# A change to a kernel

A Trainium2 kernel in raw Bass. Each change is traced through the code before it is run; then its result is given, and at the end why.

## The inputs

From the reference program:

~~~python
kernel_name = 'mk_gnn_ffn_d2_gnn_r32_59a282'
~~~

The reference program's inputs, by name, type and shape:

~~~text
x: float32 [3125, 256]
src: int32 [53125]
dst: int32 [53125]
L0_gnn_Wq: float32 [256, 256]
L0_gnn_bq: float32 [256]
L0_gnn_Wk: float32 [256, 256]
L0_gnn_bk: float32 [256]
L0_gnn_Wv: float32 [256, 256]
L0_gnn_bv: float32 [256]
L0_ffn_W_fx: float32 [256, 512]
L0_ffn_b_fx: float32 [512]
L0_ffn_W_x: float32 [256, 512]
L0_ffn_b_x: float32 [512]
L0_ffn_W_slice: float32 [64, 64]
L0_ffn_b_slice: float32 [64]
L0_ffn_W_q: float32 [64, 64]
L0_ffn_W_k: float32 [64, 64]
L0_ffn_W_v: float32 [64, 64]
L0_ffn_W_out: float32 [512, 256]
L0_ffn_b_out: float32 [256]
L0_ffn_temperature: float32 [1, 8, 1, 1]
L1_gnn_Wq: float32 [2, 256, 256]
L1_gnn_Wk: float32 [2, 256, 256]
L1_gnn_Wv: float32 [2, 256, 256]
L1_gnn_Wo: float32 [2, 256, 256]
L1_gnn_ln_g: float32 [2, 256]
L1_gnn_ln_b: float32 [2, 256]
L1_gnn_w1: float32 [256, 1024]
L1_gnn_b1: float32 [1024]
L1_gnn_w2: float32 [1024, 256]
L1_gnn_b2: float32 [256]
L1_ffn_W_gat: float32 [256, 16]
L1_ffn_att_src: float32 [4, 4]
L1_ffn_att_dst: float32 [4, 4]
L1_ffn_b_gat: float32 [16]
L1_ffn_ln_gamma: float32 [16]
L1_ffn_ln_beta: float32 [16]
L1_ffn_W1: float32 [4, 256, 512]
L1_ffn_b1: float32 [4, 512]
L1_ffn_W2: float32 [4, 512, 256]
L1_ffn_b2: float32 [4, 256]
L1_ffn_edge_index: int32 [2, 32768]
~~~

## The kernel

This version passes the check below. Parts that the changes do not touch are left out, as marked.

~~~python
from contextlib import ExitStack
import numpy as np
import concourse.bass as bass
from concourse import mybir
F32 = mybir.dt.float32
F16 = mybir.dt.float16
I32 = mybir.dt.int32
ALU = mybir.AluOpType
ACT = mybir.ActivationFunctionType
AX = mybir.AxisListType
N = 3125
P = 125
T = N // P
D = 256
KD = D // 128
G = 5
GT = T // G
GN = GT * P
SPLIT = ((0, 3 * P), (3 * P, GN))
NN = N * N
CELLS = 128 * N * T
LOWER = 1024.0
# ... lines 23 to 31 stand in the diff
    with nc.Block() as block:
        @block.sync
        def _(sp):
            for ph in phases:
                if "sync" in ph:
                    ph["sync"](sp)
        @block.scalar
        def _(act):
# ... lines 40 to 58 left out
def wait_from(eng, sem, value):
    if not (isinstance(value, int) and value <= 0):
        eng.wait_ge(sem, value)
# ... lines 62 to 65 left out
def wait_apart(eng, sem, value, passed):
    eng.wait_ge(sem, value)
    eng.sem_inc(passed, 1)
class Chip:
    def __init__(self, nc, ctx):
        self.nc, self.ctx, self.sems = nc, ctx, []
    def sem(self, name):
        self.sems.append(self.nc.alloc_semaphore(name))
        return self.sems[-1]
# ... lines 75 to 78 left out
def sb(nc, ctx, name, shape, dt=F32):
    return ctx.enter_context(nc.sbuf_tensor(name, shape, dt))
def ps(nc, ctx, name, shape):
    return ctx.enter_context(nc.psum_tensor(name, shape, F32))
def rows(ap, n):
    return ap.rearrange("(o n) -> o n", o=1).to_broadcast([n, ap.shape[0]])
def setup_phase(c, ident, ones, fold):
    zeroed, made = c.sem("zeroed"), c.sem("made")
    def gpsimd(pool):
        pool.memset(ident[:, :], 0.0).then_inc(zeroed, 1)
        pool.memset(fold[:, :], 0.0).then_inc(zeroed, 1)
        pool.memset(ones[:, :], 1.0).then_inc(zeroed, 1)
        pool.wait_ge(zeroed, 3)
        pool.affine_select(out=ident[:, :], in_=ident[:, :], compare_op=ALU.not_equal, fill=1.0, base=0,
                           pattern=[[-1, 128]], channel_multiplier=1).then_inc(made, 1)
        for q in range(4):
            pool.wait_ge(made, q + 1)
            pool.affine_select(out=fold[:, :], in_=fold[:, :], compare_op=ALU.not_equal, fill=1.0,
                               base=-32 * q, pattern=[[-1, 32]], channel_multiplier=1).then_inc(made, 1)
    return dict(gpsimd=gpsimd)
COLS = 6
def clear_phase(c, mats, zero, ident, diag_of):
    zset, looped = c.sem("zset"), c.sem("looped")
    cleared = [c.sem(f"cleared{i}") for i in range(len(mats))]
    def vector(dve):
        dve.memset(zero[:, :], 0.0).then_inc(zset, 1)
    def sync(sp):
        sp.wait_ge(zset, 1)
        for i, m in enumerate(mats):
# ... lines 108 to 110 left out
            if m is diag_of:
                sp.wait_ge(cleared[i], 16 * T)
                w = m[0:NN, :].rearrange("(r n) o -> r (n o)", n=N)
                for t in range(T):
                    sp.dma_start(w[t * P:(t + 1) * P, t * P:(t + 1) * P], ident[0:P, 0:P]).then_inc(looped, 16)
        sp.wait_ge(looped, 16 * T)
    return dict(vector=vector, sync=sync), cleared
# ... lines 118 to 136 left out
    def gpsimd(pool):
        pool.iota(spare[:, :], pattern=[[0, 1]], base=NN, channel_multiplier=1,
                  allow_small_or_imprecise_dtypes=True).then_inc(spared, 1)
        pool.memset(weight[:, :], 1.0).then_inc(spared, 1)
        pool.wait_ge(spared, 2)
        pool.affine_select(out=weight[:, :], in_=weight[:, :], compare_op=ALU.is_ge, fill=1.0 + LOWER, base=0,
                           pattern=[[1, lanes]], channel_multiplier=-1).then_inc(weighed, 1)
# ... lines 144 to 184 left out
    return dict(sync=sync, gpsimd=gpsimd, vector=vector, tensor=tensor), chosen
# ... lines 186 to 192 left out
    def gpsimd(pool):
        for clear in cleared:
            pool.wait_ge(clear, 16 * T)
        def turn(i):
            for u in range(COLS):
                if chosen is not None and u == 0:
                    pool.wait_ge(chosen, 3 * i + 3)
                pool.tensor_copy(slot_idx[:, u:u + 1], idx_all[0:lanes, bass.ds(i * COLS + u, 1)]).then_inc(staged, 1)
                pool.tensor_copy(slot_val[:, u:u + 1], val_all[0:lanes, bass.ds(i * COLS + u, 1)]).then_inc(staged, 1)
                wait_from(pool, landed[u % M], 16 * (COLS // M * i + u // M))
                wait_apart(pool, staged, 2 * COLS * i + 2 * (u + 1), passed)
                pool.indirect_dma_start(mats[u % M], bass.IndirectOffsetOnAxis(ap=slot_idx[:, u:u + 1], axis=0),
                                        slot_val[:, u:u + 1], None, compute_op=ALU.add).then_inc(landed[u % M], 16)
        peeled(pool, turns, turn)
        for m in range(M):
            pool.wait_ge(landed[m], 16 * turns * COLS // M)
    return dict(gpsimd=gpsimd)
# ... lines 210 to 231 left out
    def gpsimd(pool):
        if M == 2:
            for t in range(T):
                b = t % 2
                pool.wait_ge(loaded[b], 32 * (t // 2 + 1))
                pool.tensor_tensor(cnt[:, b, 0, :], cnt[:, b, 0, :], cnt[:, b, 1, :], ALU.add).then_inc(summed, 1)
# ... lines 238 to 258 left out
    return dict(sync=sync, gpsimd=gpsimd, vector=vector, scalar=scalar)
def norm_phase(nc, c, ctx, tag, x, h, scratch, gamma=None, beta=None):
    st = sb(nc, ctx, f"stats{tag}", [P, 3, T])
    gb = sb(nc, ctx, f"gb{tag}", [P, 2, D]) if gamma is not None else None
    done, sq, root, gin = (c.sem(f"{v}{tag}") for v in ("ln", "ln_sq", "ln_root", "ln_gb"))
# ... lines 264 to 297 left out
    return dict(sync=sync, vector=vector, scalar=scalar)
def transpose_group(pe, hs, bank, ident, ready, free, turned):
    for k in range(KD):
        for s, (lo, hi) in enumerate(SPLIT):
# ... lines 302 to 305 left out
def project_phase(nc, c, ctx, tag, h, w_dst, w_src, w_val, biases, scale, feat, v, ident, bank):
# ... lines 307 to 312 left out
    part = sb(nc, ctx, f"part{tag}", [128, 4, 2, GN], F16)
    (win, staged, turned, ht_ok, q_mm, v_mm, q_full, q_high, q_low, v_out, kept, bcol_ok) = (
        c.sem(f"{x}{tag}") for x in ("p_w", "p_stage", "p_turn", "p_ht", "p_q", "p_v", "p_full", "p_high", "p_low",
# ... lines 316 to 318 left out
    def sync(sp):
# ... lines 320 to 326 left out
        def group(g):
            for q in range(4):
                sp.wait_ge(q_low, 4 * g + q + 1)
                sp.wait_ge(q_high, 4 * g + q + 1)
                for hl in range(2):
                    sp.dma_start(feat[q // 2][hl][(q % 2) * 128:(q % 2 + 1) * 128, bass.ds(g * GN, GN)],
                                 part[:, q, hl, :]).then_inc(kept, 16)
        peeled(sp, G, group)
        sp.wait_ge(kept, 16 * 8 * G)
    def gpsimd(pool):
        def group(g):
            wait_from(pool, turned, 4 * g)
            for j in range(GT):
                pool.tensor_copy(hs[:, j, :], h[:, bass.ds(g * GT + j, 1), :].rearrange("p o n -> p (o n)")).then_inc(staged, 1)
        peeled(pool, G, group)
# ... lines 342 to 367 left out
    def scalar(act):
        if biases:
            act.wait_ge(win, 16 * nw)
            act.mul(bcol[:, 0, :], bcol[:, 0, :], scale).then_inc(bcol_ok, 1)
            act.wait_ge(bcol_ok, 1)
        def group(g):
            wait_from(act, v_mm, GT * g)
            for k in range(KD):
                for s, (lo, hi) in enumerate(SPLIT):
                    act.wait_ge(turned, 4 * g + 2 * k + s + 1)
                    act.copy(ht[:, k, lo:hi], bank[2 * k + s][:, 0:hi - lo]).then_inc(ht_ok, 1)
            for q in range(4):
                for s, (lo, hi) in enumerate(SPLIT):
# ... lines 381 to 383 left out
                    src = bank[4 + 2 * (q % 2) + s][:, 0:hi - lo]
                    sc = scale if q < 2 else 1.0
                    act.activation(full[:, q % 2, lo:hi], src, ACT.Identity, scale=sc,
                                   bias=bcol[:, q // 2, q % 2:q % 2 + 1] if biases else 0.0).then_inc(q_full, 1)
        peeled(act, G, group)
    def vector(dve):
        if biases:
            dve.wait_ge(win, 16 * nw)
        def group(g):
            for q in range(4):
# ... lines 394 to 396 left out
                dve.tensor_copy(part[:, q, 0, :], full[:, q % 2, :]).then_inc(q_high, 1)
                dve.wait_ge(q_high, 4 * g + q + 1)
                dve.tensor_tensor(part[:, q, 1, :], full[:, q % 2, :], part[:, q, 0, :], ALU.subtract).then_inc(q_low, 1)
            for j in range(GT):
                dve.wait_ge(v_mm, GT * g + j + 1)
                out = v[0:P, bass.ds(g * GT + j, 1), :].rearrange("p o n -> p (o n)")
                if biases:
                    dve.tensor_tensor(out, bank[vbank[j]][0:P, 0:D], brow[:, :], ALU.add).then_inc(v_out, 1)
                else:
# ... lines 406 to 416 stand in the diff
    PT = sb(nc, ctx, f"PT{tag}", [P, 3, 4 * P])
# ... lines 418 to 433 stand in the diff
        fd = [f.rearrange("(h d) n -> d h n", d=32) for f in feat[0]]
        fs = [f.rearrange("(h d) n -> d h n", d=32) for f in feat[1]]
# ... lines 436 to 451 stand in the diff
            sp.dma_start(wo[:, :, :], w_out.rearrange("(k p) n -> p k n", p=128)).then_inc(a_in, 16)
        if dot:
            for r in range(4):
# ... lines 455 to 717 stand in the diff
        pool.tensor_copy(hs[:, j, :], h[:, bass.ds(g * GT + j, 1), :].rearrange("p o n -> p (o n)")).then_inc(staged, 1)
def turned_out(act, g, ht, bank, turned, ht_ok):
    for k in range(KD):
        for s, (lo, hi) in enumerate(SPLIT):
            act.wait_ge(turned, 4 * g + 2 * k + s + 1)
            act.copy(ht[:, k, lo:hi], bank[2 * k + s][:, 0:hi - lo]).then_inc(ht_ok, 1)
def ffn_phase(nc, c, ctx, tag, h, x, w1, b1, w2, b2, func, experts, hidden, gate, ident, bank):
    E, M = experts, hidden // 128
    w1s = sb(nc, ctx, f"w1{tag}", [128, KD, E, hidden])
# ... lines 727 to 733 left out
    (win, staged, turned, ht_ok, up_mm, up_out, down_mm, down_b, down_out) = (
        c.sem(f"{v}{tag}") for v in ("f_w", "f_stage", "f_turn", "f_ht", "f_up", "f_mid", "f_down", "f_plus", "f_x"))
# ... lines 736 to 743 left out
    def gpsimd(pool):
        def group(g):
            stage_rows(pool, g, h, hs, turned, staged)
        peeled(pool, G, group)
# ... lines 748 to 778 left out
    def scalar(act):
        act.wait_ge(win, 64 * E)
        def group(g):
            wait_from(act, up_mm, U * E * g)
            turned_out(act, g, ht, bank, turned, ht_ok)
            for e in range(E):
                wait_from(act, down_mm, GT * (E * g + e))
                for m in range(M):
                    for s, (lo, hi) in enumerate(SPLIT):
                        act.wait_ge(up_mm, U * (E * g + e) + 2 * m + s + 1)
                        act.activation(mid[:, m, lo:hi], bank[(2 * m + s) % 4][:, 0:hi - lo], func,
                                       bias=b1s[:, e, m:m + 1]).then_inc(up_out, 1)
        peeled(act, G, group)
    def vector(dve):
        dve.wait_ge(win, 64 * E)
        def group(g):
            for e in range(E):
                for j in range(GT):
                    i = e * GT + j
                    n = E * GT * g + i
                    row = x[0:P, bass.ds(g * GT + j, 1), :].rearrange("p o n -> p (o n)")
                    dve.wait_ge(down_mm, n + 1)
                    dve.tensor_tensor(plus[:, i % 2, :], bank[4 + i % 4][0:P, 0:D], b2s[:, e, :], ALU.add).then_inc(down_b, 1)
                    dve.wait_ge(down_b, n + 1)
                    if gate is None:
                        dve.tensor_tensor(row, row, plus[:, i % 2, :], ALU.add).then_inc(down_out, 1)
# ... lines 805 to 811 left out
    return dict(sync=sync, gpsimd=gpsimd, tensor=tensor, scalar=scalar, vector=vector)
SH, SG = 8, 64
SI = SH * SG
SM = SI // 128
def slice_phase(nc, c, ctx, tag, h, a, swt, token, norm, ident, ones, bank):
# ... lines 817 to 846 left out
    def gpsimd(pool):
        pool.memset(wsl[:, :], 0.0).then_inc(wz, 1)
        def group(g):
            stage_rows(pool, g, h, hs, turned, staged)
        peeled(pool, G, group)
# ... lines 852 to 902 left out
    def scalar(act):
        act.wait_ge(win, 16 * 15)
        def group(g):
# ... lines 906 to 908 left out
            for m in range(SM):
                for s, (lo, hi) in enumerate(SPLIT):
                    n = 2 * m + s
                    act.wait_ge(xm_mm, 8 * g + n + 1)
                    act.activation(xm[:, m, lo:hi], bank[n % 4][:, 0:hi - lo], ACT.Identity,
                                   bias=bx[:, m:m + 1]).then_inc(xm_out, 1)
# ... lines 915 to 925 left out
    def vector(dve):
        def heads(ap):
# ... lines 928 to 972 left out
    return dict(sync=sync, gpsimd=gpsimd, tensor=tensor, scalar=scalar, vector=vector)
def token_phase(nc, c, ctx, a, token, norm, mix, ident, bank):
    block = sb(nc, ctx, "block", [128, SM, 128])
    w3 = sb(nc, ctx, "w3", [128, 3, 128])
    wo = sb(nc, ctx, "wo_s", [128, SM, D])
# ... lines 978 to 993 left out
    def gpsimd(pool):
        pool.memset(w3[:, :, :], 0.0).then_inc(wz, 1)
        pool.memset(block[:, :, :], 0.0).then_inc(wz, 1)
# ... lines 997 to 1005 left out
        for lo, hi in halves:
# ... lines 1007 to 1019 left out
        for lo, hi in halves:
# ... lines 1021 to 1029 left out
        for lo, hi in halves:
# ... lines 1031 to 1066 left out
    return dict(sync=sync, gpsimd=gpsimd, tensor=tensor, scalar=scalar, vector=vector)
def spread_phase(nc, c, ctx, a, swt, mix, x, bank):
    part = sb(nc, ctx, "part_s", [128, SM, GN])
# ... lines 1070 to 1074 left out
    def gpsimd(pool):
        def group(g):
            wait_from(pool, mm_ok, GT * g)
            for m in range(SM):
                pool.tensor_copy(part[:, m, :], swt[:, m, bass.ds(g * GN, GN)]).then_inc(staged, 1)
        peeled(pool, G, group)
# ... lines 1081 to 1089 left out
    def vector(dve):
        dve.wait_ge(win, 16)
        def group(g):
            for j in range(GT):
                n = GT * g + j
                row = x[0:P, bass.ds(n, 1), :].rearrange("p o n -> p (o n)")
# ... lines 1096 to 1101 left out
    return dict(sync=sync, gpsimd=gpsimd, tensor=tensor, vector=vector)
RH, RE = 4, 4
RF = RH * RE
def router_phase(nc, c, ctx, h, a, vpad, nas, nad, nad5, ident, bank):
# ... lines 1106 to 1120 left out
    def gpsimd(pool):
        pool.wait_ge(prep, 1)
        for hd in range(RH):
            pool.affine_select(out=spread[:, hd, :], in_=spread[:, hd, :], compare_op=ALU.is_ge, fill=0.0,
                               base=-RE * hd, pattern=[[0, 128]], channel_multiplier=1).then_inc(masked, 1)
            pool.wait_ge(masked, 2 * hd + 1)
            pool.affine_select(out=spread[:, hd, :], in_=spread[:, hd, :], compare_op=ALU.is_ge, fill=0.0,
                               base=RE * hd + RE - 1, pattern=[[0, 128]], channel_multiplier=-1).then_inc(masked, 1)
        def group(g):
            stage_rows(pool, g, h, hs, turned, staged)
        peeled(pool, G, group)
# ... lines 1132 to 1157 left out
    def scalar(act):
        def group(g):
# ... lines 1160 to 1165 left out
            for hd in range(RH):
                for s, (lo, hi) in enumerate(SPLIT):
                    n = 2 * hd + s
                    act.wait_ge(row_mm, 2 * RH * g + n + 1)
                    act.copy(nas[:, hd, bass.ds(g * GN + lo, hi - lo)], bank[n % 4][:, 0:hi - lo]).then_inc(row_out, 1)
        peeled(act, G, group)
    def vector(dve):
        dve.wait_ge(win, 48)
        dve.tensor_scalar(spread[:, :, :].rearrange("p h n -> p (h n)"), asrc[:, 0:1].to_broadcast([RF, RH * 128]), -1.0,
                          None, ALU.mult).then_inc(prep, 1)
# ... lines 1176 to 1185 left out
        for hd in range(RH):
            dve.tensor_tensor(p3[:, :, hd, :], vpad[:, :, hd, 0:RE],
                              adst[:, hd * RE:(hd + 1) * RE].unsqueeze(1).to_broadcast([P, T, RE]), ALU.mult).then_inc(fin, 1)
        dve.wait_ge(fin, 1 + RH)
        dve.tensor_reduce(nad[:, :], prod[:, :].rearrange("p (n e) -> p n e", e=RE), AX.X, ALU.add, negate=True).then_inc(fin, 1)
        dve.wait_ge(fin, 2 + RH)
        dve.tensor_scalar(nad5[:, :], nad[:, :], 0.2, None, ALU.mult).then_inc(fin, 1)
    return dict(sync=sync, gpsimd=gpsimd, tensor=tensor, scalar=scalar, vector=vector)
def gate_phase(nc, c, ctx, a, agg, gate):
# ... lines 1195 to 1200 left out
    more = sb(nc, ctx, "more_g", [P, T])
    win, step, act_ok = c.sem("g_win"), c.sem("g_step"), c.sem("g_act")
# ... lines 1203 to 1205 left out
    def vector(dve):
# ... lines 1207 to 1211 left out
        def row(i):
# ... lines 1213 to 1231 left out
        for e in range(RE):
            first = True
            for j in range(RE):
# ... lines 1235 to 1237 left out
                if first:
                    then(dve.tensor_tensor(rank[:, :, e], s[:, :, j], s[:, :, e], op))
                    first = False
# ... lines 1241 to 1248 left out
        then(dve.tensor_reduce(st[:, 0, :], ex[:, :, :], AX.X, ALU.add))
        then(dve.reciprocal(st[:, 1, :], st[:, 0, :]))
        then(dve.tensor_tensor(gate[:, :].rearrange("p (t e) -> p t e", t=T), ex[:, :, :], col(1, RE), ALU.mult))
    def scalar(act):
        act.wait_ge(step, 7)
        act.activation(st[:, 2, :], st[:, 1, :], ACT.Sqrt).then_inc(act_ok, 1)
        act.wait_ge(step, 13 + RE * (1 + 2 * (RE - 2)) + 3)
        act.activation(ex[:, :, :], s[:, :, :], ACT.Exp).then_inc(act_ok, 1)
    return dict(sync=sync, vector=vector, scalar=scalar)
def program(nc, a, out, stop=99):
# ... lines 1259 to 1267 stand in the diff
        X = sb(nc, ctx, "X", [P, T, D])
        col1, col2 = len_cols(a["src"], P), len_cols2(a["L1_ffn_edge_index"], 128)
        wide1, wide2 = -(-col1 // COLS) * COLS, -(-col2 // COLS) * COLS
        idx1 = sb(nc, ctx, "idx1", [P, wide1], I32)
        val1 = sb(nc, ctx, "val1", [P, wide1])
        idx2 = sb(nc, ctx, "idx2", [128, wide2], I32)
        val2 = sb(nc, ctx, "val2", [128, wide2])
        mats = [nc.dram_tensor(f"count{i}", [CELLS, 1], F32, kind="Internal").ap() for i in range(3)]
        feat = [[nc.dram_tensor(f"feat{s}{p}", [D, N], F16, kind="Internal").ap() for p in range(2)] for s in range(2)]
        x_in = c.sem("x_in")
        def load_x(sp):
            sp.dma_start(X[:, :, :], a["x"].rearrange("(t p) d -> p t d", p=P)).then_inc(x_in, 16)
            sp.wait_ge(x_in, 16)
        run_block(nc, c, setup_phase(c, ident, ones, fold), dict(sync=load_x))
        if stop <= 0:
            return store(nc, c, X, out)
        with ExitStack() as g:
            zero = sb(nc, g, "zero", [128, N])
            clear, cleared = clear_phase(c, mats, zero, ident, mats[2])
            with ExitStack() as e:
# ... lines 1288 to 1291 left out
                run_block(nc, c, dict(sync=e1["sync"]), dict(sync=e2["sync"]), clear,
                          dict(gpsimd=e1["gpsimd"]), dict(gpsimd=e2["gpsimd"]),
                          dict(tensor=e1["tensor"], vector=e1["vector"]),
                          dict(tensor=e2["tensor"], vector=e2["vector"]), sc1)
        with ExitStack() as e:
            run_block(nc, c, bias_phase(nc, c, e, "_m", mats[0:2], mats[0]))
        def graph_layer(tag, H, w, biases, scale, resid, w_out, add_eps, side=None):
            with ExitStack() as g:
                V = sb(nc, g, f"values_{tag}", [P, T, D])
                with ExitStack() as e:
                    if H is None:
                        H = sb(nc, e, f"H{tag}", [P, T, D])
                        run_block(nc, c, norm_phase(nc, c, e, tag, resid, H, V))
# ... lines 1305 to 1311 stand in the diff
                    (a["L0_gnn_bk"], a["L0_gnn_bq"], a["L0_gnn_bv"]), -32 ** -0.5, X, None, None,
                    lambda e: [scatter_phase(nc, c, e, "_g", mats[2:3], 128, col2, idx2, val2, (), None)])
        if stop <= 3:
            return store(nc, c, X, out)
        with ExitStack() as g:
            swt = sb(nc, g, "swt", [128, SM, N])
            mix = sb(nc, g, "mix", [128, SM, D])
# ... lines 1319 to 1349 left out
        with ExitStack() as g:
            gate = sb(nc, g, "gate", [P, T * RE])
            agg = sb(nc, g, "agg_r", [P, T, RF])
            with ExitStack() as e:
                run_block(nc, c, bias_phase(nc, c, e, "_g", mats[2:3], mats[2]))
            with ExitStack() as e:
                vpad = sb(nc, e, "vpad", [P, T, RH, 32])
                nas = sb(nc, e, "nas", [128, RH, N])
                nad = sb(nc, e, "nad", [P, T * RH])
                nad5 = sb(nc, e, "nad5", [P, T * RH])
                with ExitStack() as f:
                    H = sb(nc, f, "H2", [P, T, D])
                    with ExitStack() as f2:
                        run_block(nc, c, norm_phase(nc, c, f2, "r", X, H, sb(nc, f2, "scr_r", [P, T, D])))
                    run_block(nc, c, router_phase(nc, c, f, H, a, vpad, nas, nad, nad5, ident, bank))
# ... lines 1365 to 1371 stand in the diff
                H = sb(nc, e, "H3", [P, T, D])
                with ExitStack() as f:
                    run_block(nc, c, norm_phase(nc, c, f, "x", X, H, sb(nc, f, "scr_x", [P, T, D])))
                run_block(nc, c, ffn_phase(nc, c, e, "_x", H, X, a["L1_ffn_W1"], a["L1_ffn_b1"], a["L1_ffn_W2"],
                                        a["L1_ffn_b2"], ACT.Gelu, RE, 512, gate, ident, bank))
        store(nc, c, X, out)
def len_cols(v, lanes):
# ... lines 1379 to 1381 left out
def store(nc, c, X, out):
    done = c.sem("done")
    def sync(sp):
        sp.dma_start(out.rearrange("(t p) d -> p t d", p=P), X[:, :, :]).then_inc(done, 16)
        sp.wait_ge(done, 16)
    run_block(nc, c, dict(sync=sync))
# ... lines 1388 to 1402 left out
~~~

## The check

Each version is built for the chip and then run in the instruction-level simulator with its race detector on. The run must end, and the outputs must be finite and agree with the reference within bounds. A version can fail by a data race, a semaphore race, a deadlock, NaN or inf, wrong values, a read of memory that it has not written, or a refusal by the build. The simulator fills memory that was never written with NaN and refuses most reads of bytes that still belong to an earlier tile. The race detector takes semaphore waits and drains, with what follows from them, as order. Queue order serves between TensorE's matmuls and transposes, except in the row-tile case below; on another engine it does not order a compute instruction's write after an earlier compute instruction's read, whatever the distance. It also counts as data races, when nothing orders them, two engines on one PSUM bank and 32-partition quadrant, reads included; two matmuls from different row tiles of one tiling mode into one bank and quadrant; and two Pool instructions in which different Q7 cores both read or both write the same 16 partitions, the cores being counted from each operand's start partition. A wait on an engine's compute instruction covers its earlier compute instructions. Most reads of SBUF or PSUM bytes last written under another tensor's name are refused, padding included.

## Change 1, to the kernel above

~~~diff
--- before.py
+++ after.py
@@ -23,9 +23,13 @@
 FAR = 1e30
 EMPTY = 1e20
 LN_EPS = 1e-5
-CHUNKS = ((0, 1000), (1000, 2000), (2000, 3000), (3000, N))
 GROUPS = tuple(tuple(range(4 * j, min(4 * j + 4, T))) for j in range(7))
+GROUP_COLS = tuple((4 * P * j, min(4 * P * (j + 1), N)) for j in range(7))
 LAST = len(GROUPS) - 1
+BIAS_COLS = ((0, 1000), (1000, 2000), (2000, 3000), (3000, N))
+EXP_COLS = ((0, 1000), (1000, 2000), (2000, N))
+EXP_NEED = {0: 0, 2: 1, 4: 2}
+EXP_AT = (0, 2, 4)
 ON_ACT = (0, 2, 4, 5, 6)
 ON_DVE = (1, 3)
 def run_block(nc, c, *phases):
@@ -406,11 +410,13 @@
                     dve.tensor_copy(out, bank[vbank[j]][0:P, 0:D]).then_inc(v_out, 1)
         peeled(dve, G, group)
     return dict(sync=sync, gpsimd=gpsimd, tensor=tensor, scalar=scalar, vector=vector)
-def attention_phase(nc, c, ctx, tag, heads, width, feat, gat, bias, v, resid, w_out, add_eps, ident, fold, bank, pairs):
+def attention_phase(nc, c, ctx, tag, heads, width, feat, gat, bias, v, resid, w_out, add_eps, ident, fold, bank):
     H = heads
     dot = feat is not None
-    NC = len(CHUNKS) if dot else 1
-    s_bank, t_bank, o_bank = bank[0:4], bank[4:6], bank[6:8]
+    pieces = GROUP_COLS if dot else EXP_COLS
+    NC = len(pieces)
+    NE = len(EXP_COLS)
+    s_bank, t_bank, o_bank = bank[0:3], bank[3:6], bank[6:8]
     slots = 4
     S = sb(nc, ctx, f"S{tag}", [P, slots, N])
     B = sb(nc, ctx, f"B{tag}", [P, N])
@@ -418,16 +424,20 @@
     PTL = sb(nc, ctx, f"PTL{tag}", [P, 2, P])
     O4 = sb(nc, ctx, f"O4{tag}", [128, 2, P])
     low = sb(nc, ctx, f"low{tag}", [P, H, NC])
-    z = sb(nc, ctx, f"z{tag}", [P, H])
-    rz = sb(nc, ctx, f"rz{tag}", [P, 2, H])
+    least = sb(nc, ctx, f"least{tag}", [P, H])
+    z = sb(nc, ctx, f"z{tag}", [P, H, NE])
+    rz = sb(nc, ctx, f"rz{tag}", [P, 3, H])
     agg = sb(nc, ctx, f"agg{tag}", [P, H * width])
-    names = ("a_in", "a_dA", "a_dB", "a_qk", "a_min", "a_exp", "a_turn", "a_evA", "a_evD", "a_pv", "a_o", "a_fold",
-             "a_small", "a_fin", "a_aggT", "a_aggC", "a_wo", "a_res", "a_t", "a_passed")
-    (a_in, d_a, d_b, s_qk, s_min, s_exp, s_turn, s_evA, s_evD, s_pv, s_o, s_fold, s_small, s_fin, s_aggT, s_aggC,
-     s_wo, s_res, s_t, s_passed) = (c.sem(f"{x}{tag}") for x in names)
-    b_in = [c.sem(f"a_b{i}{tag}") for i in range(len(CHUNKS))]
+    names = ("a_in", "a_dA", "a_dB", "a_qk", "a_red", "a_least", "a_exp", "a_turn", "a_evA", "a_evD", "a_pv", "a_o",
+             "a_fold", "a_small", "a_fin", "a_aggT", "a_aggC", "a_wo", "a_res", "a_fifth", "a_sum", "a_row", "a_passed")
+    (a_in, d_a, d_b, s_qk, s_red, s_least, s_exp, s_turn, s_evA, s_evD, s_pv, s_o,
+     s_fold, s_small, s_fin, s_aggT, s_aggC, s_wo, s_res, s_fifth, s_sum, s_row, s_passed) = (
+        c.sem(f"{x}{tag}") for x in names)
+    b_in = [c.sem(f"a_b{i}{tag}") for i in range(len(BIAS_COLS))]
     biasv = bias[0:NN, :].rearrange("(t p n) o -> t p (n o)", p=P, n=N)
     HH = H // 2
+    b_free = (2, 4, 6, 7) if dot else (1, 2, 3, 3)
+    b_need = {0: (0,), 2: (1,), 4: (2,), 6: (3,)} if dot else {0: (0,), 1: (1,), 2: (2, 3)}
     if dot:
         A = sb(nc, ctx, f"A{tag}", [128, H, N], F16)
         Dt = sb(nc, ctx, f"Dt{tag}", [128, H, P], F16)
@@ -436,16 +446,21 @@
     else:
         nas, nad5, nad = gat
         T5 = sb(nc, ctx, f"T5{tag}", [P, 2, N])
+        row5 = sb(nc, ctx, f"row5{tag}", [P, H])
     if w_out is not None:
         wo = sb(nc, ctx, f"wo{tag}", [128, KD, D])
         aggT = sb(nc, ctx, f"aggT{tag}", [128, KD, P])
+    def before(t, h, n=1):
+        return (t, h - n) if h >= n else (t - 1, h - n + H)
+    def behind(t, h, n):
+        return (t, h + n) if h + n < H else (t + 1, h + n - H)
     def dst_half(sp, t, half):
         for r in range(4):
             with nc.allow_non_contiguous_dma(reason="125 float16 of a row"):
                 sp.dma_start(Dt[32 * r:32 * r + 32, half * HH:(half + 1) * HH, :],
                              fd[r // 2][:, half * HH:(half + 1) * HH, bass.ds(t * P, P)]).then_inc((d_a, d_b)[half], 16)
-    def bias_chunk(sp, t, i):
-        lo, hi = CHUNKS[i]
+    def bias_part(sp, t, i):
+        lo, hi = BIAS_COLS[i]
         sp.dma_start(B[:, lo:hi], biasv[t][:, lo:hi]).then_inc(b_in[i], 16)
     def sync(sp):
         if w_out is not None:
@@ -455,263 +470,282 @@
                 sp.dma_start(A[32 * r:32 * r + 32, :, :], fs[r % 2]).then_inc(a_in, 16)
             for half in range(2):
                 dst_half(sp, 0, half)
-        for i in range(len(CHUNKS)):
-            bias_chunk(sp, 0, i)
+        for i in range(len(BIAS_COLS)):
+            bias_part(sp, 0, i)
         with sp.Fori(0, T - 1) as t:
             if dot:
                 for half in range(2):
                     sp.wait_ge(s_qk, NC * (H * t + (half + 1) * HH))
                     dst_half(sp, t + 1, half)
-            for i in range(len(CHUNKS)):
-                sp.wait_ge(s_min, NC * (H * t + H - 1) + min(i, NC - 1) + 1)
-                bias_chunk(sp, t + 1, i)
+            for i in range(len(BIAS_COLS)):
+                sp.wait_ge(s_red, NC * (H * t + H - 1) + b_free[i])
+                bias_part(sp, t + 1, i)
     def tensor(pe):
-        pe.wait_ge(a_in, 16 * ((4 if dot else 0) + (w_out is not None))) if dot or w_out is not None else None
-        def scores(t, h, i, skip):
+        if dot or w_out is not None:
+            pe.wait_ge(a_in, 16 * ((4 if dot else 0) + (w_out is not None)))
+        def scores(t, h, j, first=False):
             if not dot:
                 return
             k = H * t + h
-            if i == 0 and h == 0:
+            if j == 0 and h == 0:
                 pe.wait_ge(d_a, 64 * (t + 1))
-            if i == 0 and h == HH:
+            if j == 0 and h == HH:
                 pe.wait_ge(d_b, 64 * (t + 1))
-            if not skip:
-                pe.wait_ge(s_min, NC * k + i - 1)
-            lo, hi = CHUNKS[i]
-            for b, x in enumerate(range(lo, hi, 500)):
-                n = min(500, hi - x)
-                mm = pe.matmul(s_bank[2 * (i % 2) + b][0:P, 0:n], Dt[:, h, :], A[:, h, x:x + n], start=True, stop=True)
-            mm.then_inc(s_qk, 1)
+            if j >= 3:
+                pe.wait_ge(s_red, NC * k + j - 2)
+            elif not first:
+                pe.wait_ge(s_red, NC * (k - 1) + (LAST, 4, 5)[j] + 1)
+            lo, hi = GROUP_COLS[j]
+            pe.matmul(s_bank[j % 3][0:P, 0:hi - lo], Dt[:, h, :], A[:, h, lo:hi], start=True,
+                      stop=True).then_inc(s_qk, 1)
+        def copied(t, h, j):
+            k = H * t + h
+            if j in ON_ACT:
+                pe.wait_ge(s_evA, len(ON_ACT) * k + ON_ACT.index(j) + 1)
+            else:
+                pe.wait_ge(s_evD, len(ON_DVE) * k + ON_DVE.index(j) + 1)
         def turn(t, h, j, first):
             k = H * t + h
-            if j == 0:
-                pe.wait_ge(s_exp, k + 1)
-            if j < 2:
-                if not first:
-                    pe.wait_ge(s_evA, 5 * (k - 1) + ON_ACT.index(5 + j) + 1)
-            elif j - 2 in ON_ACT:
-                pe.wait_ge(s_evA, 5 * k + ON_ACT.index(j - 2) + 1)
-            else:
-                pe.wait_ge(s_evD, 2 * k + ON_DVE.index(j - 2) + 1)
+            if j in EXP_NEED:
+                pe.wait_ge(s_exp, NE * k + EXP_NEED[j] + 1)
+            if j >= 3:
+                copied(t, h, j - 3)
+            elif not first:
+                copied(*before(t, h), (LAST, 4, 5)[j])
             for i, s in enumerate(GROUPS[j]):
-                mm = pe.transpose(t_bank[(h + j) % 2][0:P, i * P:(i + 1) * P], S[0:P, h % slots, s * P:(s + 1) * P], ident[0:P, 0:P])
+                mm = pe.transpose(t_bank[j % 3][0:P, i * P:(i + 1) * P], S[0:P, h % slots, s * P:(s + 1) * P],
+                                  ident[0:P, 0:P])
             mm.then_inc(s_turn, 1)
         def weigh(t, h, j, first):
             k = H * t + h
             if j == 0 and not (first and h < 2):
                 pe.wait_ge(s_fin, k - 1)
-            if j in ON_ACT:
-                pe.wait_ge(s_evA, 5 * k + ON_ACT.index(j) + 1)
-            else:
-                pe.wait_ge(s_evD, 2 * k + ON_DVE.index(j) + 1)
+            copied(t, h, j)
             for i, s in enumerate(GROUPS[j]):
                 w = PT[0:P, j % 3, i * P:(i + 1) * P] if j < LAST else PTL[0:P, h % 2, :]
-                mm = pe.matmul(o_bank[h % 2][32 * i:32 * i + 32, 0:P],
-                               v[0:P, s, 32 * h:32 * h + 32], w, start=(j == 0),
-                               stop=(j == LAST if i == 0 else j == LAST - 1))
+                mm = pe.matmul(o_bank[h % 2][32 * i:32 * i + 32, 0:P], v[0:P, s, 32 * h:32 * h + 32], w,
+                               start=(j == 0), stop=(j == LAST if i == 0 else j == LAST - 1))
             mm.then_inc(s_pv, 1)
         def fold_head(t, h):
             k = H * t + h
             pe.wait_ge(s_o, k + 1)
             pe.matmul(o_bank[h % 2][0:P, 128:160], O4[:, h % 2, :], fold[:, :], start=True,
                       stop=True).then_inc(s_fold, 1)
-        def out_project(t):
-            if w_out is None:
-                return
+        def turn_agg(t):
             pe.wait_ge(s_fin, H * (t + 1))
             for k in range(KD):
                 mm = pe.transpose(t_bank[1][:, k * P:(k + 1) * P], agg[0:P, k * 128:(k + 1) * 128], ident[0:P, 0:P])
             mm.then_inc(s_aggT, 1)
+        def out_project(t):
             pe.wait_ge(s_aggC, t + 1)
             for k in range(KD):
-                mm = pe.matmul(t_bank[0][0:P, 0:D], aggT[:, k, :], wo[:, k, :], start=(k == 0), stop=(k == KD - 1))
+                mm = pe.matmul(t_bank[2][0:P, 0:D], aggT[:, k, :], wo[:, k, :], start=(k == 0), stop=(k == KD - 1))
             mm.then_inc(s_wo, 1)
         def tile(t, first=False, last=False):
             for h in range(H):
-                ahead = not (last and h >= H - 2)
-                t2, h2 = (t, h + 2) if h + 2 < H else (t + 1, h + 2 - H)
                 for j in range(LAST + 1):
-                    if j == 4 and h == 1 and not first and w_out is not None:
-                        pe.wait_ge(s_evA, 5 * (H * t + h) + ON_ACT.index(2) + 1)
-                        pe.wait_ge(s_evD, 2 * (H * t + h) + ON_DVE.index(3) + 1)
-                        out_project(t - 1)
+                    if w_out is not None and not first and h == 2 and j == 2:
                         pe.wait_ge(s_res, t)
                     turn(t, h, j, first and h == 0)
-                    if j == 1 and not (first and h == 0):
-                        fold_head(*((t, h - 1) if h else (t - 1, H - 1)))
-                    if j < len(CHUNKS) and ahead:
-                        scores(t2, h2, j, False)
-                    if j >= 1:
-                        weigh(t, h, j - 1, first)
-                weigh(t, h, LAST, first)
+                    if not (last and h >= H - 2):
+                        scores(*behind(t, h, 2), j)
+                    if j >= 2:
+                        weigh(t, h, j - 2, first)
+                    elif not (first and h == 0):
+                        weigh(*before(t, h), LAST - 1 + j, first)
+                    if j == 3 and not (first and h == 0):
+                        fold_head(*before(t, h))
+                    if w_out is not None and not first:
+                        if h == 1 and j == LAST:
+                            copied(t, h, 4)
+                            turn_agg(t - 1)
+                        if h == 2 and j == 0:
+                            copied(t, 1, 5)
+                            out_project(t - 1)
         for h in range(2):
-            for i in range(NC if dot else 0):
-                scores(0, h, i, h == 0 and i < 2)
+            for j in range(LAST + 1):
+                scores(0, h, j, h == 0)
         tile(0, first=True)
         with pe.Fori(1, T - 1) as t:
             tile(t)
         tile(T - 1, last=True)
+        for j in (LAST - 1, LAST):
+            weigh(T - 1, H - 1, j, False)
         fold_head(T - 1, H - 1)
-        out_project(T - 1)
+        if w_out is not None:
+            turn_agg(T - 1)
+            out_project(T - 1)
     def vector(dve):
-        def lowest(t, h, first):
+        def reduce_piece(t, h, i):
             k = H * t + h
-            if not first:
+            lo, hi = pieces[i]
+            if i == 0 and not (isinstance(t, int) and k < slots):
                 dve.wait_ge(s_turn, 7 * (k - slots + 1))
-            if not dot:
-                lowest_gat(t, h, first)
-                return
-            for i, (lo, hi) in enumerate(CHUNKS):
-                if h == 0:
-                    dve.wait_ge(b_in[i], 16 * (t + 1))
-                if i:
-                    dve.wait_ge(s_min, NC * k + i)
+            if h == 0:
+                for b in b_need.get(i, ()):
+                    dve.wait_ge(b_in[b], 16 * (t + 1))
+            if dot:
                 wait_apart(dve, s_qk, NC * k + i + 1, s_passed)
-                w = hi - lo
-                sc = slice(0, w) if w <= 500 else slice(0, 500)
-                if w > 500:
-                    src = pairs[i % 2][0:P, :, 0:500]
-                    out = S[:, h % slots, lo:hi].rearrange("p (b n) -> p b n", n=500)
-                    b = B[:, lo:hi].rearrange("p (b n) -> p b n", n=500)
-                else:
-                    src, out, b = pairs[i % 2][0:P, 0, sc], S[:, h % slots, lo:hi], B[:, lo:hi]
-                dve.tensor_tensor_reduce(out, src, b, 1.0, EMPTY if i == 0 else low[:, h, i - 1:i], ALU.add, ALU.min,
-                                         low[:, h, i:i + 1]).then_inc(s_min, 1)
-        def lowest_gat(t, h, first):
+                src = s_bank[i % 3][0:P, 0:hi - lo]
+            else:
+                if i == 0:
+                    dve.wait_ge(s_fifth, k + 1)
+                src = T5[:, h % 2, lo:hi]
+                dve.scalar_tensor_tensor(out=src, in0=nas[0:P, h, lo:hi], scalar=nad[0:P, bass.ds(t * H + h, 1)],
+                                         in1=src, op0=ALU.add, op1=ALU.min).then_inc(s_row, 1)
+                wait_apart(dve, s_row, NC * k + i + 1, s_passed)
+            dve.tensor_tensor_reduce(S[:, h % slots, lo:hi], src, B[:, lo:hi], 1.0, EMPTY, ALU.add, ALU.min,
+                                     low[:, h, i:i + 1]).then_inc(s_red, 1)
+        def reduce_all(t, h):
             k = H * t + h
-            if h == 0:
-                for i in range(len(CHUNKS)):
-                    dve.wait_ge(b_in[i], 16 * (t + 1))
-            dve.wait_ge(s_t, k + 1)
-            dve.scalar_tensor_tensor(out=T5[:, h % 2, :], in0=nas[0:P, h, :], scalar=nad[0:P, bass.ds(t * H + h, 1)],
-                                     in1=T5[:, h % 2, :], op0=ALU.add, op1=ALU.min).then_inc(s_res, 1)
-            wait_apart(dve, s_res, k + 1, s_passed)
-            dve.tensor_tensor_reduce(S[:, h % slots, :], T5[:, h % 2, :], B[:, :], 1.0, EMPTY, ALU.add, ALU.min,
-                                     low[:, h, 0:1]).then_inc(s_min, 1)
+            dve.wait_ge(s_red, NC * (k + 1))
+            dve.tensor_reduce(least[:, h:h + 1], low[:, h, :], AX.X, ALU.min).then_inc(s_least, 1)
         def copy_out(t, h, j):
             k = H * t + h
             dve.wait_ge(s_turn, 7 * k + j + 1)
-            if j < 3:
-                if not (isinstance(t, int) and t == 0 and h == 0):
-                    dve.wait_ge(s_pv, 7 * (k - 1) + j + 4)
+            if j >= 3:
+                dve.wait_ge(s_pv, 7 * k + j - 2)
+            elif not (isinstance(t, int) and k == 0):
+                dve.wait_ge(s_pv, 7 * (k - 1) + j + 4)
+            n = len(GROUPS[j]) * P
+            dve.tensor_copy(PT[:, j % 3, 0:n], t_bank[j % 3][0:P, 0:n]).then_inc(s_evD, 1)
+        def row_sum(t, h, part):
+            k = H * t + h
+            if part == 0:
+                dve.wait_ge(s_exp, NE * (k + 1))
+                dve.tensor_reduce(rz[:, 0, h:h + 1], z[:, h, :], AX.X, ALU.add).then_inc(s_small, 1)
+            elif part == 1:
+                dve.wait_ge(s_small, 3 * k + 1)
+                dve.tensor_scalar(rz[:, 1, h:h + 1], rz[:, 0, h:h + 1], add_eps if add_eps else 1e-16, None,
+                                  ALU.add if add_eps else ALU.max).then_inc(s_small, 1)
             else:
-                dve.wait_ge(s_pv, 7 * k + j - 2)
-            n = len(GROUPS[j]) * P
-            dve.tensor_copy(PT[:, j % 3, 0:n], t_bank[(h + j) % 2][0:P, 0:n]).then_inc(s_evD, 1)
+                dve.wait_ge(s_small, 3 * k + 2)
+                dve.reciprocal(rz[:, 2, h:h + 1], rz[:, 1, h:h + 1]).then_inc(s_small, 1)
         def finish(t, h):
             k = H * t + h
-            dve.wait_ge(s_exp, k + 1)
-            dve.tensor_scalar(rz[:, 0, h:h + 1], z[:, h:h + 1], add_eps if add_eps else 1e-16, None,
-                              ALU.add if add_eps else ALU.max).then_inc(s_small, 1)
-            dve.wait_ge(s_small, 2 * k + 1)
-            dve.reciprocal(rz[:, 1, h:h + 1], rz[:, 0, h:h + 1]).then_inc(s_small, 1)
-            dve.wait_ge(s_small, 2 * k + 2)
+            dve.wait_ge(s_small, 3 * k + 3)
             dve.wait_ge(s_fold, k + 1)
             if h == 0 and w_out is not None and not (isinstance(t, int) and t == 0):
                 dve.wait_ge(s_aggT, t)
-            dve.tensor_scalar(agg[:, width * h:width * (h + 1)], o_bank[h % 2][0:P, 128:128 + width], rz[:, 1, h:h + 1],
-                              None, ALU.mult).then_inc(s_fin, 1)
+            dve.tensor_scalar(agg[:, width * h:width * (h + 1)], o_bank[h % 2][0:P, 128:128 + width],
+                              rz[:, 2, h:h + 1], None, ALU.mult).then_inc(s_fin, 1)
         def residual(t):
             row = resid[0:P, bass.ds(t, 1), 0:H * width].rearrange("p o n -> p (o n)")
-            if w_out is None:
-                dve.wait_ge(s_fin, H * (t + 1))
-                if dot:
-                    dve.tensor_tensor(row, row, agg[:, :], ALU.add).then_inc(s_res, 1)
-                else:
-                    dve.tensor_copy(row, agg[:, :]).then_inc(s_aggC, 1)
+            if w_out is not None:
+                dve.wait_ge(s_wo, t + 1)
+                dve.tensor_tensor(row, row, t_bank[2][0:P, 0:D], ALU.add).then_inc(s_res, 1)
+                return
+            dve.wait_ge(s_fin, H * (t + 1))
+            if dot:
+                dve.tensor_tensor(row, row, agg[:, :], ALU.add).then_inc(s_res, 1)
             else:
-                dve.wait_ge(s_wo, t + 1)
-                dve.tensor_tensor(row, row, t_bank[0][0:P, 0:D], ALU.add).then_inc(s_res, 1)
+                dve.tensor_copy(row, agg[:, :]).then_inc(s_res, 1)
         def tile(t, first=False, last=False):
             for h in range(H):
-                if h == 1 and w_out is None and not first:
+                more = not (last and h >= H - 2)
+                done = not (first and h == 0)
+                if w_out is None and h == 1 and not first:
                     residual(t - 1)
-                if not (last and h >= H - 2):
-                    t2, h2 = (t, h + 2) if h + 2 < H else (t + 1, h + 2 - H)
-                    if dot:
-                        pass
-                    copy_out(t, h, 1)
-                    lowest(t2, h2, first and h + 2 < slots)
-                    copy_out(t, h, 3)
-                else:
-                    copy_out(t, h, 1)
-                    copy_out(t, h, 3)
-                if not (first and h == 0):
-                    finish(*((t, h - 1) if h else (t - 1, H - 1)))
-                if h == 1 and w_out is not None and not first:
-                    residual(t - 1)
+                for j in range(LAST + 1):
+                    if more and dot:
+                        reduce_piece(*behind(t, h, 2), j)
+                    elif more and j in (0, 2, 4):
+                        reduce_piece(*behind(t, h, 2), j // 2)
+                    if j in ON_DVE:
+                        copy_out(t, h, j)
+                    if j in (0, 2, 4) and done:
+                        row_sum(*before(t, h), j // 2)
+                    if w_out is not None and h == 2 and j == 2 and not first:
+                        residual(t - 1)
+                if more:
+                    reduce_all(*behind(t, h, 2))
+                if done:
+                    finish(*before(t, h))
         for h in range(2):
-            lowest(0, h, True)
+            for i in range(NC):
+                reduce_piece(0, h, i)
+            reduce_all(0, h)
         tile(0, first=True)
         with dve.Fori(1, T - 1) as t:
             tile(t)
         tile(T - 1, last=True)
+        for part in range(3):
+            row_sum(T - 1, H - 1, part)
         finish(T - 1, H - 1)
         residual(T - 1)
-        if not dot:
-            dve.wait_ge(s_aggC, T)
+        dve.wait_ge(s_res, T)
     def scalar(act):
-        def weights(t, h):
+        def weights(t, h, i):
             k = H * t + h
-            act.wait_ge(s_min, NC * (k + 1))
-            act.activation(S[:, h % slots, :], S[:, h % slots, :], ACT.Exp, bias=low[:, h, NC - 1:NC], scale=-1.0,
-                           accum_out=z[:, h:h + 1]).then_inc(s_exp, 1)
-        def copy_out(t, h, j, first):
+            lo, hi = EXP_COLS[i]
+            if i == 0:
+                act.wait_ge(s_least, k + 1)
+            act.activation(S[:, h % slots, lo:hi], S[:, h % slots, lo:hi], ACT.Exp, bias=least[:, h:h + 1], scale=-1.0,
+                           accum_out=z[:, h, i:i + 1]).then_inc(s_exp, 1)
+        def copy_out(t, h, j):
             k = H * t + h
             act.wait_ge(s_turn, 7 * k + j + 1)
             if j == LAST:
-                if not (first and h < 2):
+                if not (isinstance(t, int) and k < 2):
                     act.wait_ge(s_pv, 7 * (k - 1))
-                act.copy(PTL[:, h % 2, :], t_bank[(h + j) % 2][0:P, 0:P]).then_inc(s_evA, 1)
+                act.copy(PTL[:, h % 2, :], t_bank[j % 3][0:P, 0:P]).then_inc(s_evA, 1)
                 return
             if j >= 3:
                 act.wait_ge(s_pv, 7 * k + j - 2)
-            elif not (first and h == 0):
+            elif not (isinstance(t, int) and k == 0):
                 act.wait_ge(s_pv, 7 * (k - 1) + j + 4)
             n = len(GROUPS[j]) * P
-            act.copy(PT[:, j % 3, 0:n], t_bank[(h + j) % 2][0:P, 0:n]).then_inc(s_evA, 1)
-        def sums_out(t, h, first=False):
+            act.copy(PT[:, j % 3, 0:n], t_bank[j % 3][0:P, 0:n]).then_inc(s_evA, 1)
+        def sums_out(t, h):
             k = H * t + h
             act.wait_ge(s_pv, 7 * (k + 1))
-            if not (first and h < 2):
+            if not (isinstance(t, int) and k < 2):
                 act.wait_ge(s_fold, k - 1)
             act.copy(O4[:, h % 2, :], o_bank[h % 2][:, 0:P]).then_inc(s_o, 1)
-        def fifth(t, h):
-            if dot:
-                return
-            k = H * t + h
-            if not (isinstance(t, int) and t == 0 and h < 2):
-                act.wait_ge(s_min, k - 1)
-            act.activation(T5[:, h % 2, :], nas[0:P, h, :], ACT.Identity, scale=0.2,
-                           bias=nad5[0:P, bass.ds(t * H + h, 1)]).then_inc(s_t, 1)
         def agg_out(t):
-            if w_out is not None:
-                act.wait_ge(s_aggT, t + 1)
-                act.copy(aggT[:, :, :], t_bank[1][:, 0:KD * P].rearrange("p (k n) -> p k n", k=KD)).then_inc(s_aggC, 1)
+            act.wait_ge(s_aggT, t + 1)
+            act.copy(aggT[:, :, :], t_bank[1][:, 0:KD * P].rearrange("p (k n) -> p k n", k=KD)).then_inc(s_aggC, 1)
         def tile(t, first=False, last=False):
             for h in range(H):
-                if not (first and h == 0):
-                    sums_out(*((t, h - 1) if h else (t - 1, H - 1)), first=first)
-                copy_out(t, h, 0, first)
-                copy_out(t, h, 2, first)
-                if h == 1 and not first:
-                    agg_out(t - 1)
-                if not (last and h == H - 1):
-                    weights(*((t, h + 1) if h + 1 < H else (t + 1, 0)))
-                for j in (4, 5, 6):
-                    copy_out(t, h, j, first)
-                if not (last and h >= H - 3):
-                    fifth(*((t, h + 3) if h + 3 < H else (t + 1, h + 3 - H)))
-        for h in range(3):
-            fifth(0, h)
-        weights(0, 0)
+                for j in range(LAST + 1):
+                    if j in ON_ACT:
+                        copy_out(t, h, j)
+                    if w_out is not None and h == 2 and j == 0 and not first:
+                        agg_out(t - 1)
+                    if j in EXP_AT and not (last and h == H - 1):
+                        weights(*behind(t, h, 1), EXP_AT.index(j))
+                    if j == 2 and not (first and h == 0):
+                        sums_out(*before(t, h))
+        for i in range(NE):
+            weights(0, 0, i)
         tile(0, first=True)
         with act.Fori(1, T - 1) as t:
             tile(t)
         tile(T - 1, last=True)
         sums_out(T - 1, H - 1)
-        agg_out(T - 1)
-    return dict(sync=sync, tensor=tensor, vector=vector, scalar=scalar)
+        if w_out is not None:
+            agg_out(T - 1)
+    def gpsimd(pool):
+        def fifth(t, h):
+            k = H * t + h
+            if h == 0:
+                if not (isinstance(t, int) and t == 0):
+                    pool.wait_ge(s_fifth, k)
+                pool.tensor_copy(row5[:, :], nad5[0:P, bass.ds(t * H, H)]).then_inc(s_sum, 1)
+                pool.wait_ge(s_sum, t + 1)
+            if not (isinstance(t, int) and k < 2):
+                pool.wait_ge(s_red, NC * (k - 1))
+            pool.tensor_scalar(T5[:, h % 2, :], nas[0:P, h, :], 0.2, row5[:, h:h + 1], ALU.mult,
+                               ALU.add).then_inc(s_fifth, 1)
+        for h in range(H):
+            fifth(0, h)
+        with pool.Fori(1, T) as t:
+            for h in range(H):
+                fifth(t, h)
+    phase = dict(sync=sync, tensor=tensor, vector=vector, scalar=scalar)
+    if not dot:
+        phase["gpsimd"] = gpsimd
+    return phase
 def stage_rows(pool, g, h, hs, turned, staged):
     wait_from(pool, turned, 4 * g)
     for j in range(GT):
@@ -1259,9 +1293,7 @@
     ctx = ExitStack()
     with ctx:
         c = Chip(nc, ctx)
-        pairs = [ctx.enter_context(nc.psum_tensor(f"pair{i}", [128, 2, 512], F32)) for i in range(2)]
-        bank = [pairs[i // 2][:, i % 2, :] for i in range(4)]
-        bank += [ps(nc, ctx, f"bank{i}", [128, 512])[:, :] for i in range(4, 8)]
+        bank = [ps(nc, ctx, f"bank{i}", [128, 512])[:, :] for i in range(8)]
         ident = sb(nc, ctx, "ident", [128, 128])
         ones = sb(nc, ctx, "ones", [128, 128])
         fold = sb(nc, ctx, "fold", [128, 32])
@@ -1305,7 +1337,7 @@
                     run_block(nc, c, project_phase(nc, c, e, tag, H, *w, biases, scale, feat, V, ident, bank))
                 with ExitStack() as e:
                     att = attention_phase(nc, c, e, tag, 8, 32, feat, None, mats[0], V, resid, w_out, add_eps,
-                                          ident, fold, bank, pairs)
+                                          ident, fold, bank)
                     extra = side(e) if side else []
                     run_block(nc, c, att, *extra)
         graph_layer("0", None, (a["L0_gnn_Wk"], a["L0_gnn_Wq"], a["L0_gnn_Wv"]),
@@ -1365,7 +1397,7 @@
                 with ExitStack() as f:
                     vv = vpad[:, :, :, :].rearrange("p t h e -> p t (h e)")
                     run_block(nc, c, attention_phase(nc, c, f, "r", RH, RE, None, (nas, nad5, nad), mats[2], vv, agg,
-                                                  None, 1e-16, ident, fold, bank, pairs))
+                                                  None, 1e-16, ident, fold, bank))
                 with ExitStack() as f:
                     run_block(nc, c, gate_phase(nc, c, f, a, agg, gate))
             with ExitStack() as e:
~~~

### Trace

1. The diff in order.
 - Constants: CHUNKS becomes GROUP_COLS (seven pieces of 500 columns, last 3000..3125), BIAS_COLS, EXP_COLS, EXP_NEED, EXP_AT.
 - Attention header: `pairs` goes; s_bank = banks 0-2, t_bank = 3-5, o_bank = 6-7; new `least`, `z` [P,H,3], `rz` [P,3,H], `row5`; new semaphores.
 - sync: the bias reload is gated by `b_free`.
 - tensor: scores per 500 columns, weigh lags two groups, aggregate projection moves to head 2.
 - vector: per-piece reduce, `least`, split row sums, residual.
 - scalar: Exp in three pieces. gpsimd: `fifth` moves to Pool.
 - program: eight separate PSUM banks.

2. Space. In PSUM eight [128,512] fp32 tensors fill eight 2 KiB banks. In SBUF, `least`, `z`, `rz`, `low` and `row5` add under 400 bytes per partition with H=8.

3. Scores and reduce, dot, NC=7. Prologue heads 0 and 1: head 0 pieces 0-2 need no s_red wait; piece 3 waits s_red ≥ 1, then reuses bank 0. Head 1 piece 0 waits 7*0+6+1=7 (piece 6 of head 0, bank 0), piece 1 waits 5 (piece 4, bank 1), piece 2 waits 6 (piece 5, bank 2). For j≥3, NC*k+j-2 means piece j-3 done. All bank owners match. DVE waits s_qk ≥ 7k+i+1 and writes S[h%4].

4. S slot reuse. DVE writes S slot of k after s_turn ≥ 7(k-3), that is head k-4 all transposed. Exp's in-place access precedes those transposes through s_exp. For t=0, h<4 it is skipped. In `tile(0)` k=4 arises at h=2: wait 7, reached. Between Fori tiles, `behind` gives t+1 with t symbolic, so the waits are issued. B reuse: b_free (2,4,6,7): part 0 (0..1000) is read by pieces 0,1; part 1 by 2,3; part 2 by 4,5; part 3 by 6. They match. `b_need` at pieces 0,2,4,6 also matches. The gat case: pieces (0,1000),(1000,2000),(2000,N); free (1,2,3,3) and need {2:(2,3)} match.

5. `low` and `least`. `low[:,h,i]` is rewritten one t later by DVE; the earlier reader is the DVE tensor_reduce for (t-1,h). Is that write after read ordered? Since the detector does not take queue order here on DVE, a wait or an explicit drain is needed, and a chain of waits gives the order: reduce increments s_least; ACT waits s_least ≥ k+1, then Exp, s_exp, PE turn, s_turn; DVE waits s_turn ≥ 7(k'-3) before k'=k+8 (piece 0). That covers k+4's head, past k. For H=4, k'=k+4: s_turn ≥ 7(k+1), head k turned, which follows Exp and so s_least k+1. Closed. `least` is read by Exp and rewritten later behind the same chain: closed. The first write of least: s_red wait covers low.

6. z. Exp accumulates z[:,h,i] on ACT; row_sum part 0 on DVE waits s_exp ≥ 3(k+1). ACT rewrites z[:,h] for k+H after s_least ≥ k+H+1. DVE's reduce_all for k+H is issued after row_sum(k); does a wait on it cover the earlier read? A wait on an engine's compute instruction covers its earlier compute instructions, so yes provided program order: row_sum(k) runs in head k+1's slot, reduce_all(k+H) in head k+H-2's slot. For H=4 these are k+1 and k+2: earlier. Closed.

7. rz. Part 0 of k+H writes rz[:,0,h], read by part 1 of k. Part 2 of k waits s_small ≥ 3k+2, and part 1 of k+1 waits ≥ 3k+4, so the order holds transitively. rz[:,2,h] is read by finish(k), rewritten by part 2 of k+H. finish increments s_fin; PE weigh j=0 waits s_fin ≥ k'-1 for k', then s_pv, which DVE copy_out waits. By k+H, H=4: DVE copy_out(k+3,3) waits s_pv ≥ 7(k+3)+1, so weigh(k+3,0) done, which waited s_fin ≥ k+2, hence finish k+1. Closed.

8. Turn banks and copies. turn j<3 for head k waits copies 6,4,5 of head k-1, banks 0,1,2 mod 3: right. j≥3 waits copy j-3. PT slot j%3: copy j≥3 waits weigh j-3 (7k+j-2). j<3 waits 7(k-1)+j+4, i.e. weigh j+3 of k-1: slots 0,1,2 last used by 3,4,5 (6 uses PTL). Right. PTL: 7(k-1) covers weigh 6 of k-2. Right.

9. PE order and deadlock. Slot h: turn j, scores(k+2,j), weigh(k,j-2), or for j=0,1 weigh(k-1,5),(k-1,6). fold_head(k-1) at j=3. turn(k,3) waits copy 0 of k, which waits s_pv ≥ 7(k-1)+4, weigh 3 of k-1, issued at j=5 of head k-1. turn(k,4): copy 1 on DVE waits weigh 4 of k-1, issued at j=6. turn(k,5): copy 2 waits weigh 5 of k-1, issued at j=0. turn(k,6) needs copy 3, needing weigh 0, at j=2. weigh(k,4) at j=6 needs copy 4, which needs weigh 1 at j=3. turn(k+1,0) needs copy 6 after turn 6. All are issued earlier.

10. DVE order versus PE. In slot k: reduce(k+2,0) needs scores(k+2,0), issued after turn(k,0), which needs s_exp 3k+1 and copy 6 of k-1. reduce(k+2,j) comes before copy_out j. Scores(k+2,3) follows turn(k,3), waiting ACT copy 0. scores(k+2,4) follows turn(k,4), which waits DVE copy 1, issued after reduce(k+2,1). turn(k,6) waits DVE copy 3, issued after reduce(k+2,3). Fine. row_sum(k-1,0) at j=0 needs exp of k-1, done in ACT slot k-2. reduce_piece's s_turn wait for k+2: 7(k-1), done. finish(k-1) at the end needs fold at PE j=3, needing sums_out(k-1) in ACT after copy 2 and Exp piece 1 of k+1; Exp needs s_least k+2, issued by DVE at slot k-1. Weigh(k,0) at j=2 needs s_fin ≥ k-1, finish(k-2) in slot k-1: issued. finish(k-2) needs only fold(k-2) in PE slot k-1. No cycle.

11. o_bank. fold_head(k-1) writes columns 128:160 of the bank with `start=True`, after weigh 6 of k-1 at j=1. ACT sums_out reads 0:P, then s_o. DVE reads after s_fold. weigh(k+1,0) waits s_fin ≥ k. O4: ACT waits s_fold ≥ k-1. Closed.

12. Projection. turn_agg(t-1) at h=1, j=6, after `copied(t,1,4)` frees t_bank[1]; t_bank[1] was last turned by j=4. It waits s_fin ≥ H*t: finish(t-1,7) is at the end of DVE slot h=0, reached. The next turn into t_bank[1] is (2,1): it waits copied(1,4) only, but needs agg_out's read finished. At h=2, j=0 out_project waits s_aggC ≥ t before turn(2,1): covered. ACT agg_out is at h=2, j=0 after copy_out(2,0), which needs turn(2,0), issued before. out_project writes t_bank[2] after `copied(t,1,5)`; turn(2,2) waits s_res ≥ t. DVE residual is at h=2, j=2 and needs s_wo only, issued at PE j=0. DVE before it: reduce(4,1), copy 1, reduce(4,2). PE at h=2, j=2 stalls at s_res before scores(4,2). DVE at j=2 first calls `reduce_piece(*behind(t,2,2), 2)`, which waits s_qk ≥ 7(k+2)+3, and only then `residual(t-1)`.

13. Is that circular? PE order at h=2, j=2: `pe.wait_ge(s_res, t)`, `turn`, then `scores(..., 2)` that increments s_qk to 7(k+2)+3. DVE order in j=2: `reduce_piece` waiting for exactly that, then copy (2 not in ON_DVE), row_sum, then residual incrementing s_res to t. At t=1, k=10: PE waits s_res ≥ 1 before scores for head 12 piece 2; s_qk stands at 86 (7*12+2); DVE waits s_qk ≥ 87. s_res is incremented only by residual when w_out is given, and residual(0) lies behind that wait.

14. Does it apply? `behind(t,2,2)` gives h=4, `more` holds for h=2 even in the last tile, and the scores are dot only, H=8. Does a graph layer pass w_out? The printed layer call passes `None` for the second graph layer, and the layer-0 arguments are left out. graph_layer takes `w_out`, the phase keeps code loading `wo` from it, and the router call passes None; layer "0" is thus the only possible user. Its `resid` argument and biases differ from the other's, so w_out there is very probably set.

15. Gat path. Pool `tensor_scalar` reads SBUF with a row5 scalar. T5 slot reuse waits s_red ≥ 3(k-1), so head k-2 is finished. row5 rewrite waits s_fifth ≥ k. DVE waits s_fifth. `residual` increments s_res, final wait T. This holds.

16. Forecast: if layer 0 carries w_out, PE and DVE wait on each other at t=1, h=2, j=2 on every schedule, before anything later can fail. The remaining doubt is only the unprinted argument.

Verdict before the run: it deadlocks (chance of passing: 6 in 100).

### Result

The version deadlocked.

~~~text
DeadlockException: Deadlock detected!
simulate(): machine quiescent with 5 timeline(s) still parked — deadlock:
  Core 0: DVE waits for PE, PE waits for DVE.
  The program has branches, so an instruction said to be still to come may never run.
  Core 0: DVE is stuck at I-9608 (EventSemaphore, just before kernel.py:597): a_qk1 (Sem103) is 86 and must be >= 87. PE I-11011 (Matmult, kernel.py:499) adds 1 on each pass of its loop, and PE is stuck in that loop at I-11307; 97 more instructions would add to it.
  Core 0: PE is stuck at I-11307 (RegisterAlu, just before kernel.py:516): a_res1 (Sem118) is 0 and must be >= 1. DVE I-9615 (TensorTensor, kernel.py:636) would add 1, but comes 6 instructions after I-9608, where DVE is stuck; 2 more instructions would add to it.
  Core 0: PL is stuck at I-12736 (EventSemaphore, just before kernel.py:80): barrier_Pool_Activation_PE_DVE_SP_gather (Sem96) is 0 and must be >= 4. SP I-12733 (Drain) would add 1, but comes 20 instructions after I-23050, where SP is stuck; 111 more instructions would add to it.
  Core 0: ACT is stuck at I-8640 (EventSemaphore, just before kernel.py:698): a_turn1 (Sem107) is 72 and must be >= 73. PE I-11003 (Matmult, kernel.py:516) adds 1 on each pass of its loop, and PE is stuck in that loop at I-11307; 111 more instructions would add to it.
  Core 0: SP is stuck at I-23050 (FusedRegOps, just before kernel.py:460): a_qk1 (Sem103) is 86 and must be >= 112. PE I-11011 (Matmult, kernel.py:499) adds 1 on each pass of its loop, and PE is stuck in that loop at I-11307; 97 more instructions would add to it.
~~~

## Trying a fix

Step 13 found this fault. DVE is stuck at a_qk1 86 of 87, in `reduce_piece` for head 12, piece 2; PE at a_res1 0 of 1. The TensorTensor six instructions behind DVE's wait is `residual(0)`. The names carry tag 1, so step 14 named the wrong layer.

~~~diff
--- before.py
+++ after.py
@@ -648,4 +648,6 @@
                     residual(t - 1)
                 for j in range(LAST + 1):
+                    if w_out is not None and h == 2 and j == 2 and not first:
+                        residual(t - 1)
                     if more and dot:
                         reduce_piece(*behind(t, h, 2), j)
@@ -656,6 +658,4 @@
                     if j in (0, 2, 4) and done:
                         row_sum(*before(t, h), j // 2)
-                    if w_out is not None and h == 2 and j == 2 and not first:
-                        residual(t - 1)
                 if more:
                     reduce_all(*behind(t, h, 2))
~~~

`residual(t - 1)` now needs only `s_wo`, which PE raises at head 2, j=0, before its `s_res` wait. DVE's earlier work there, pieces 0 and 1, copy 1 and part 0 of head 1's row sum, is fed by PE's j=0 and j=1 and by ACT's earlier Exp of head 1, so the ring opens. No count changes and no space is added, and `t_bank[2]` stays held until `s_res`. The remaining risk is a fault in the Pool path of the router, which the deadlock kept from running. Chance of passing: 86 in 100.

The patched version passed the check.

The pass confirms the cause: with `residual(t - 1)` ahead of `reduce_piece`, PE and DVE no longer wait on each other, and the router's Pool path passed too. The patched version was not run on a chip. The patch cures the fault with no added semaphore or wait. It gives up nothing: PE issues the scores of piece 2 only after its wait for `s_res`, so DVE could never begin that piece before the residual. Both hunks are one move.

## Why change 1 failed

The deciding rule, stated by the Trainium skill in "Trainium Architecture — The Big Picture", is that each engine has its own instruction stream and they synchronize only through semaphores, so a chip should hang too (inferred, not run).

Before the change PE waited for s_res at `j == 4`, when all four score chunks (`j < len(CHUNKS)`) were already issued, so DVE's `lowest` could finish first.

The trace in hindsight. Steps 12 and 13 decided it, and they hold.

Step 14 is false in "the layer-0 arguments are left out": `graph_layer("0", None, ...` runs straight on into the printed arguments `X, None, None`, so layer "0" has no w_out, and the call that step 14 gives to "the second graph layer" is that of layer "0" itself. Its "layer "0" is thus the only possible user" is false too: the stalled phase carries tag 1, so its call likely stands in left-out lines. Step 16 repeats "if layer 0 carries w_out".

Step 10 is false in "needs only fold(k-2)": `finish` also waits on s_small, and at h = 0 with w_out, after the first tile, on s_aggT; neither closes a cycle.

The first run settles that some layer carries w_out. The router path of step 15 was not settled by it; the patched version's pass bears it out.

To carry over. When a wait for another engine's result is moved into a loop of interleaved pieces, list what each engine issues before its side of the handshake in that same trip, and check that the producer is not first waiting for a piece that the consumer issues after its wait.
